# A change to a kernel

A Trainium2 kernel in raw Bass. Each change is traced through the code before it is run; then its result is given, and at the end why.

## The kernel

This version passes the check below. Parts that the changes do not touch are left out, as marked.

~~~python
from contextlib import ExitStack
import concourse.bass as bass
from concourse import mybir
ALU = mybir.AluOpType
ACT = mybir.ActivationFunctionType
AX = mybir.AxisListType
F32 = mybir.dt.float32
BF16 = mybir.dt.bfloat16
F16 = mybir.dt.float16
I32 = mybir.dt.int32
P = 128
N, D = 3125, 256
E = 50000
HID = 128
NB = -(-N // P)
TAIL = N - (NB - 1) * P
NPAD = NB * P
# ... lines 18 to 24 left out
NE = 8
# ... lines 26 to 41 left out
VG = -(-(N + GU) // P)
# ... lines 43 to 50 left out
CMPW = 8
assert STEPS == ET + VG - 1 and STEPS % (2 * CHK) == 0 and VG * P == CMPW * STEPS and RING % BT == 0
BIG = 1e38
SLOPE = 0.2
TJ = (2 * N + NE * (P - 1)) // P
GRP = 8
# ... lines 57 to 64 stand in the diff
assert NB == NG * GB
UE = 256
UT = -(-E // UE)
UG = 8
GRPS = -(-UT // UG)
VB = -(-(N + GRPS) // P)
# ... lines 71 to 73 left out
HOT = 3
PER = 4 * HOT
WK = -(-(UT + WN) // PER) * PER
KW = NB * WIN
ABLK = NB * P
MEMW = 53200
# ... lines 80 to 85 stand in the diff
    def value(self):
        return self.n if self.i is None else self.i * self.per + self.n
    def mark(self, ins):
        self.n += 1
        return ins.then_inc(self.sem, 1)
    def link(self, ins):
        self.mark(ins)
        self.eng.wait_ge(self.sem, self.value())
    def enter(self, i, per):
        self.i, self.per, self.first = i, per, self.n
# ... lines 96 to 99 left out
def build(nc, a, out):
    with ExitStack() as ctx:
        mem = ctx.enter_context(nc.sbuf_tensor("mem", [P, MEMW], F32))
        place = [0]
        def sb(name, shape, dt=F32, at=None):
            if at is not None:
                place[0] = at
            size = 1
            for n in shape[1:]:
                size *= n
            words = -(-size * mybir.dt.size(dt) // 4)
            ap = mem[0:shape[0], place[0]:place[0] + words]
            place[0] += words
            assert place[0] <= MEMW, (name, place[0])
            if dt != F32:
                ap = ap.bitcast(dt)[:, 0:size]
            names = ["a", "b", "c", "d"][:len(shape) - 1]
            return ap if len(names) == 1 else ap.rearrange("p (" + " ".join(names) + ") -> p " + " ".join(names), **dict(zip(names, shape[1:])))
        def row():
            return -(-place[0] // LINE) * LINE
        def sem(name):
            return ctx.enter_context(nc.semaphore(name))
        units = nc.dram_tensor("units", (UT, UE), I32).ap()
        table3 = nc.dram_tensor("table3", (NPAD, ROW), F32).ap()
        table_d = nc.dram_tensor("table_d", (DUMP + NPAD, HEADS), F32).ap()
        xn_d = nc.dram_tensor("xn_d", (NPAD, XROW), F32).ap()
        eps = sb("eps", [P, 1])
        one = sb("one", [P, 1])
        iotaP = sb("iotaP", [P, 1])
# ... lines 129 to 133 left out
        iotaC = sb("iotaC", [P, P])
# ... lines 135 to 138 left out
        zeros = sb("zeros", [P, KW], BF16, at=place[0] - 2 * HID)
        place[0] += 2 * HID - KW // 2
        RPX = sb("RPX", [P, NB], I32)
        TID = sb("TID", [P, 2, EC], I32)
# ... lines 143 to 155 left out
        base = place[0]
# ... lines 157 to 170 left out
        RG = sb("RG", [P, WK + 2 * LINE], I32, at=row())
        iotaH = sb("iotaH", [P, KW], F16)
        assert place[0] <= second + NB * 3 * HID // 2
        SI2 = sb("SI2", [P, 2, UE], I32, at=base)
        DI2 = sb("DI2", [P, 2, UE], I32)
# ... lines 176 to 179 left out
        SRCI = sb("SRCI", [P, WK, 2], I32)
        SLI = sb("SLI", [P, WK, 2], I32)
# ... lines 182 to 184 left out
        WI = sb("WI", [P, WK], I32)
        iotaV = sb("iotaV", [P, VB * P])
        CMPV = sb("CMPV", [P, 2, VB * P], BF16)
        CMPD = sb("CMPD", [P, 2, NPAD], BF16)
        EL2 = sb("EL2", [P, 2], I32)
        EP2 = sb("EP2", [P, 2], I32)
# ... lines 191 to 196 left out
        tcI = sb("tcI", [P, 2], I32)
        tcS = sb("tcS", [P, 2], I32)
        tcM = sb("tcM", [P, 2], I32)
        tcO = sb("tcO", [P, 2])
        DMC = sb("DMC", [P, 3])
        TDI = sb("TDI", [P, NB], I32)
# ... lines 203 to 208 left out
        ROWS = sb("ROWS", [P, NB, UE], I32)
        LT = sb("LT", [P, GB, UE])
        XL = sb("XL", [P, NB, D])
        XTL = sb("XTL", [P, 2, NPAD])
# ... lines 213 to 221 left out
        X = sb("X", [P, NB, D], at=base)
# ... lines 223 to 225 left out
        IDX = sb("IDX", [P, STEPS], I32)
        DLOC = sb("DLOC", [P, STEPS])
        RG2 = sb("RG2", [P, STEPS], I32, at=row())
# ... lines 229 to 245 left out
        XTF = sb("XTF", [P, NB * ROW])
        XT = XTF[:, 0:2 * NPAD].rearrange("p (k n) -> p k n", k=2)
# ... lines 248 to 252 left out
        ring = sb("ring", [P, RING, ROW], at=ringAt)
# ... lines 254 to 270 left out
        SI = sb("SI", [P, EC, P], I32, at=late)
        DI = sb("DI", [P, EC, P], I32)
        SF = sb("SF", [P, EC, P])
        DF = sb("DF", [P, EC, P])
        S = sb("S", [P, EC, STEPS])
# ... lines 276 to 278 left out
        WIB = sb("WIB", [P, STEPS], I32)
        EPI = sb("EPI", [P, EC], I32)
        ENI = sb("ENI", [P, EC], I32)
        ELI = sb("ELI", [P, EC], I32)
        EPV = sb("EPV", [P, EC], I32)
        EPU = sb("EPU", [P, 1], I32)
# ... lines 285 to 317 left out
        topf = sb("topf", [P, NE])
        sel = sb("sel", [NE, 3])
        gate = sb("gate", [P, 2, NE])
        gbbc = sb("gbbc", [P, NE])
        b1r32 = sb("b1r32", [NE * FC, P])
        CW = sb("CW", [P, NB, NE])
# ... lines 324 to 331 stand in the diff
        ringf = shared
        ohf = OH[:, :, :, :].rearrange("p h s n -> p (h s n)")
        GT = ringf[:, 0:NB * NE * NE].rearrange("p (b e j) -> p b e j", e=NE, j=NE)
        EQ = ringf[:, NB * NE * NE:2 * NB * NE * NE].rearrange("p (b e j) -> p b e j", e=NE, j=NE)
        o = 2 * NB * NE * NE
        def over(size):
            nonlocal o
            o += size
            return ringf[:, o - size:o]
        RK = over(NB * NE).rearrange("p (b e) -> p b e", e=NE)
        SELB = over(NB * NE // 2).bitcast(BF16)
        TEF = over(TJ)
        TEI = over(TJ).bitcast(I32)
        sizes = over(NE)
        sizesI = over(NE).bitcast(I32)
        ntiles = over(NE)
        upto = over(NE)
        POS = over(NB * 2).rearrange("p (b s) -> p b s", s=2)
        POSI = over(NB * 2).bitcast(I32).rearrange("p (b s) -> p b s", s=2)
        valid = over(1)
        early = TEF[:, 0:NE]
        PAIR = 2 * NB
        iotaF = over(P // 2).bitcast(F16)
        LOI = over(PAIR).bitcast(I32)
        HII = over(PAIR).bitcast(I32)
        LOH = over(PAIR).bitcast(F16).rearrange("p (m e) -> p m e", e=2)
        HIH = over(PAIR).bitcast(F16).rearrange("p (m e) -> p m e", e=2)
        IDXT = over(TJ).bitcast(I32)
# ... lines 360 to 365 stand in the diff
        assert o <= 8192
        HIT = GT.rearrange("p b e j -> p (b e j)")[:, 0:PAIR * TJ // 2].bitcast(BF16).rearrange("p (m n) -> p m n", n=TJ)
        VALS = XTF[:, 0:PAIR * TJ].bitcast(BF16).rearrange("p (m w n) -> p m w n", w=2, n=TJ)
        TOT = GT.rearrange("p b e j -> p (b e j)")[:, 0:NB * NE]
        INCL = GT.rearrange("p b e j -> p (b e j)")[:, NB * NE:2 * NB * NE]
        OFF = GT.rearrange("p b e j -> p (b e j)")[:, 2 * NB * NE:3 * NB * NE]
        SLOT = EQ.rearrange("p b e j -> p (b e j)")[:, 0:NB * NE].rearrange("p (b e) -> p b e", e=NE)
        SLOTM = EQ.rearrange("p b e j -> p (b e j)")[:, NB * NE:2 * NB * NE].rearrange("p (b e) -> p b e", e=NE)
        TCMP = EQ.rearrange("p b e j -> p (b e j)")[:, 2 * NB * NE:2 * NB * NE + TJ * NE].rearrange("p (t e) -> p t e", e=NE)
        W2A = [ohf.rearrange("p (e d) -> p e d", e=NE)] + [hf[:, c * NE * D:(c + 1) * NE * D].rearrange("p (e d) -> p e d", e=NE) for c in range(FC - 1)]
        XST = LOTW[:, 0:XBUF * XROW].rearrange("p (u d) -> p u d", d=XROW)
        XSTT = XTF[:, 768:1280].rearrange("p (u k n) -> p u k n", u=2, k=2)
        HTT = XTF[:, 1280:2304].rearrange("p (u f n) -> p u f n", u=2, f=FC)
        YST = XTF[:, 4864:4864 + YBUF * D].rearrange("p (u d) -> p u d", d=D)
# ... lines 380 to 387 left out
        consts = sem("consts")
# ... lines 389 to 426 left out
        inv_done = sem("inv_done")
        experts_in = sem("experts_in")
        b2_in = sem("b2_in")
        xs_in = [sem(f"xs_in{u}") for u in range(XBUF // 2)]
        tile_t_ps = sem("tile_t_ps")
        tile_x_ready = sem("tile_x_ready")
        first_in = [sem(f"first_in{u}") for u in range(2)]
        tile_h_ps = sem("tile_h_ps")
        tile_h_ready = sem("tile_h_ready")
        tile_y_ps = sem("tile_y_ps")
# ... lines 437 to 443 stand in the diff
        std2_ready = sem("std2_ready")
        ln2_ready = sem("ln2_ready")
        tr2_ready = sem("tr2_ready")
        xt2_ready = sem("xt2_ready")
        h3_ps = sem("h3_ps")
        h3_ready = sem("h3_ready")
# ... lines 450 to 457 left out
        ad_clear = sem("ad_clear")
# ... lines 459 to 519 left out
        def _(sp):
# ... lines 521 to 530 left out
                else:
                    sp.dma_start(XL[:, g * GB:NB - 1, :], a["x"][g * GB * P:(NB - 1) * P, :].rearrange("(b p) d -> p b d", p=P)).then_inc(x_in[g], 16)
                    sp.dma_start(XL[0:TAIL, NB - 1, :], a["x"][(NB - 1) * P:N, :]).then_inc(x_in[g], 16)
            sp.wait_ge(edges_in, 16 * 8)
            sp.dma_start(units[0:P, :], DI2[:, 0, :]).then_inc(units_out, 16)
            sp.dma_start(units[P:UT, :], DI2[0:UT - P, 1, :]).then_inc(units_out, 16)
# ... lines 537 to 543 stand in the diff
            sp.wait_ge(agg_ps, VB + 4)
            for g in range(NG):
                if g < NG - 1:
                    sp.dma_start(X[:, g * GB:(g + 1) * GB, :], a["x"][g * GB * P:(g + 1) * GB * P, :].rearrange("(b p) d -> p b d", p=P)).then_inc(x_in[g], 16)
                else:
                    sp.dma_start(X[:, g * GB:NB - 1, :], a["x"][g * GB * P:(NB - 1) * P, :].rearrange("(b p) d -> p b d", p=P)).then_inc(x_in[g], 16)
                    sp.dma_start(X[0:TAIL, NB - 1, :], a["x"][(NB - 1) * P:N, :]).then_inc(x_in[g], 16)
# ... lines 551 to 580 left out
            taken = [sp.alloc_register(f"taken{k}") for k in range(2)]
            sp.load(taken, topi[0:1, 0:2])
            for k in range(2):
                e = sp.snap(taken[k], min_val=0, max_val=NE - 1)
                sp.dma_start(W1E[:, k, :, :], ff0["W1"].rearrange("e (k p) f -> p e k f", p=P)[:, bass.ds(e, 1), :, :]).then_inc(w_ready[k], 16)
                sp.dma_start(W2E[:, k, :, :], ff0["W2"].rearrange("e (c p) d -> p e c d", p=P)[:, bass.ds(e, 1), :, :]).then_inc(w_ready[k], 16)
# ... lines 587 to 603 left out
            for c in range(len(CH)):
                sp.wait_ge(x_ready, 2 * NG + c + 1)
                if c < len(CH) - 1:
                    sp.dma_start(out[C0[c] * P:(C0[c] + CH[c]) * P, :].rearrange("(b p) d -> p b d", p=P), X[:, C0[c]:C0[c] + CH[c], :]).then_inc(out_in, 16)
                else:
                    sp.dma_start(out[C0[c] * P:N, :], X[0:TAIL, C0[c], :]).then_inc(out_in, 16)
                sp.wait_ge(ln3_ready, c + 1)
                sp.dma_start(xn_d[C0[c] * P:(C0[c] + CH[c]) * P, 0:D].rearrange("(b p) d -> p b d", p=P), XN[:, C0[c]:C0[c] + CH[c], :]).then_inc(xn_out, 16)
            for c in range(1, FC):
                sp.dma_start(W2A[c], ff1["W2"][:, c * P:(c + 1) * P, :].rearrange("e p d -> p e d")).then_inc(experts_in, 16)
            sp.wait_ge(routed, 1)
            sp.dma_start(xn_d[:, D:XROW].rearrange("(b p) e -> p b e", p=P), CW[:, :, :]).then_inc(xn_out, 16)
# ... lines 616 to 622 stand in the diff
            pool.memset(DI2[:, :, :], PADROW).then_inc(pads, 1)
            pool.memset(EP2[:, :], PADROW).then_inc(pads, 1)
            pool.wait_ge(pads, 3)
            pool.memset(EP2[0:1, 0:1], 0).then_inc(pads, 1)
            pool.memset(XL[:, NB - 1, :], 0.0).then_inc(pads, 1)
            pool.iota(iotaC[:, :], [[1, P]], base=0, channel_multiplier=0, allow_small_or_imprecise_dtypes=True).then_inc(consts, 1)
            pool.iota(iotaP[:, :], [[0, 1]], base=0, channel_multiplier=1, allow_small_or_imprecise_dtypes=True).then_inc(consts, 1)
            pool.iota(tc2[:, :], [[P, 2]], base=0, channel_multiplier=1, allow_small_or_imprecise_dtypes=True).then_inc(consts, 1)
            pool.iota(tc2m[:, :], [[P, 2]], base=-1, channel_multiplier=1, allow_small_or_imprecise_dtypes=True).then_inc(consts, 1)
            pool.iota(iotaV[:, :], [[1, VB * P]], base=0, channel_multiplier=0, allow_small_or_imprecise_dtypes=True).then_inc(consts, 1)
            pool.iota(DMC[:, :], [[-P, 3]], base=2 * P + 1, channel_multiplier=1, allow_small_or_imprecise_dtypes=True).then_inc(consts, 1)
            pool.iota(DV[:, :], [[P, NB]], base=0, channel_multiplier=1, allow_small_or_imprecise_dtypes=True).then_inc(consts, 1)
            pool.iota(iotaH[:, :], [[1, KW]], base=0, channel_multiplier=0, allow_small_or_imprecise_dtypes=True).then_inc(consts, 1)
            pool.iota(tcol[:, :], [[P, EC]], base=0, channel_multiplier=1, allow_small_or_imprecise_dtypes=True).then_inc(consts, 1)
            pool.memset(zeros[:, :], 0.0).then_inc(consts, 1)
            pool.memset(eps[:, :], EPS).then_inc(consts, 1)
            pool.memset(one[:, :], 1.0).then_inc(consts, 1)
            pool.memset(ones1[:, :], 1.0).then_inc(consts, 1)
            pool.memset(RP[:, NB:NB + 1], float(UT * UE)).then_inc(consts, 1)
            pool.memset(identX[:, :], 0.0).then_inc(consts, 1)
            pool.memset(identb[:, :], 0.0).then_inc(consts, 1)
            pool.memset(SH1[:, :], 0.0).then_inc(consts, 1)
            pool.memset(SH2[:, :], 0.0).then_inc(consts, 1)
            pool.wait_ge(consts, 18)
            for sq, off, n in ((identX, 1, P + 1), (identb, 0, P), (SH1, -1, P), (SH2, P - 1, P)):
                pool.affine_select(out=sq[:, :], in_=sq[:, :], compare_op=ALU.not_equal, fill=1.0, base=off,
                                   pattern=[[-1, n]], channel_multiplier=1).then_inc(consts, 1)
            pool.wait_ge(units_out, 32)
            pool.wait_ge(units_ready, 2)
            for b in range(NB):
                pool.indirect_dma_start(ROWS[:, b, :], None, units[:, :],
                                        bass.IndirectOffsetOnAxis(ap=TDI[:, b:b + 1], axis=0)).then_inc(row_in[b // GB], 16)
            pool.iota(TID[:, 0, :], [[P, EC]], base=0, channel_multiplier=1).then_inc(gat_consts, 1)
            pool.iota(TID[:, 1, :], [[P, EC]], base=-1, channel_multiplier=1).then_inc(gat_consts, 1)
            pool.iota(DMG[:, :], [[-P, 2]], base=P + 1, channel_multiplier=1, allow_small_or_imprecise_dtypes=True).then_inc(gat_consts, 1)
# ... lines 658 to 663 left out
            for n in range(2):
                for v in range(VB):
                    if n * VB + v >= 2:
                        pool.wait_ge(picked, n * VB + v - 1)
                    if n == 1 and v == 11:
                        pool.wait_ge(agg_ps, VB + 10)
                        pool.memset(SI[:, :, :], 0).then_inc(plan_pads, 1)
                        pool.memset(DI[:, :, :], NPAD - 1).then_inc(plan_pads, 1)
                        pool.memset(EPI[:, :], NPAD - 1).then_inc(plan_pads, 1)
                        pool.memset(ENI[:, :], NPAD - 1).then_inc(plan_pads, 1)
                        pool.memset(EPU[:, :], 1 << 20).then_inc(plan_pads, 1)
                        pool.iota(iotaK[:, :], [[1, STEPS]], base=0, channel_multiplier=0, allow_small_or_imprecise_dtypes=True).then_inc(gat_consts, 1)
# ... lines 676 to 678 left out
                    for j in (1, 2):
                        ins = pool.tensor_scalar(CV[:, (n * VB + v) % 2, j, :], iotaC[:, :], DM[:, j, v:v + 1], None, ALU.is_equal)
                    ins.then_inc(pick_ready, 1)
            pool.wait_ge(picked, 2 * VB)
            pool.wait_ge(o_ps, NB)
            pool.memset(TRI[:, :], 1.0).then_inc(consts, 1)
            pool.memset(ones[:, :], 1.0).then_inc(consts, 1)
# ... lines 686 to 694 stand in the diff
                for b in range(C0[c], C0[c] + CH[c]):
                    pool.indirect_dma_start(table_d[:, :], bass.IndirectOffsetOnAxis(ap=RPX[:, b:b + 1], axis=0), H[:, b, D + HEADS:ROW], None).then_inc(ad_out, 16)
            pool.wait_ge(t_out, 16 * len(CH))
            for c in range(EC):
                pool.indirect_dma_start(ADF[:, c, :], None, table3[:, :],
                                        bass.IndirectOffsetOnAxis(ap=DI[:, c, 0:1], axis=0)).then_inc(first_ad, 16)
            for t in range(ET):
# ... lines 702 to 705 left out
                pool.indirect_dma_start(ring[:, t % RING, :], None, table3[:, :],
                                        bass.IndirectOffsetOnAxis(ap=IDX[:, t:t + 1], axis=0)).then_inc(row_in[t // BT % (RING // BT)], 16)
# ... lines 708 to 710 left out
            for b in range(NB):
                for j in range(2):
                    ins = pool.tensor_scalar(CVA[:, b, j, :], iotaC[:, :], DMV[:, 1 - j, b + j:b + j + 1], None, ALU.is_equal)
# ... lines 714 to 722 left out
                    pool.wait_ge(own_scaled, c + 1)
                    pool.tensor_tensor(rows, rows, biasbc[:, :].unsqueeze(1).broadcast_to([P, n, D]), ALU.add).then_inc(self_done, 1)
            def fetch_rows(j):
                if j >= XBUF:
                    pool.wait_ge(tile_t_ps, j - XBUF + 1)
# ... lines 728 to 739 stand in the diff
                fetch_rows(j)
            pool.wait_ge(inv_done, 2)
            pool.wait_ge(out_in, 16 * len(CH))
            pool.wait_ge(ad_clear, 32)
            for j in range(TJ):
                add_rows(j)
                if j + XBUF < TJ:
                    fetch_rows(j + XBUF)
        @block.scalar
        def _(act):
# ... lines 750 to 755 left out
            act.wait_ge(consts, CONSTS)
# ... lines 757 to 788 left out
            def window_pair(bank, to):
                return (adj[:, to:to + ABLK] if isinstance(to, int) else adj[:, bass.ds(to, ABLK)]).rearrange("p (h v) -> p h v", h=NB)[:, :, 0:2 * WIN].rearrange("p h (w v) -> p h w v", w=2),                     flat[:, bass.ds(bank, 1024)].rearrange("p (w n) -> p w n", w=2)[:, :, 0:KW].rearrange("p w (h v) -> p h w v", h=NB)
            EV = PER // 2
            regs = [act.alloc_register(f"act_w{u}") for u in range(4 * EV)]
            for i in range(WK // PER):
                if i % 2 == 0:
                    n = min(2 * EV, WK // 2 - i * EV)
                    act.load(regs[0:n], RG[64:65, i * EV:i * EV + n])
                    act.load(regs[2 * EV:2 * EV + n], RG[96:97, i * EV:i * EV + n])
                for u in range(EV):
                    bank = act.snap(regs[i % 2 * EV + u], min_val=0, max_val=6 * 512)
                    to = act.snap(regs[(2 + i % 2) * EV + u], min_val=0, max_val=(VB - 1) * ABLK + P - 2 * WIN)
# ... lines 801 to 864 left out
            pool_of = regs + [act.alloc_register(f"act_s{u}") for u in range(4 * CHK - 4 * EV)]
            step_regs = [[pool_of[(2 * i + n) * CHK:(2 * i + n + 1) * CHK] for n in range(2)] for i in range(2)]
            def fetch(q, n):
                row = (34, 96)[n]
                if q < STEPS // CHK:
                    act.load(step_regs[q % 2][n], RG2[row:row + 1, q * CHK:(q + 1) * CHK])
            def take_step(k):
# ... lines 872 to 875 left out
                bank = act.snap(step_regs[q % 2][0][u], min_val=0, max_val=3 * 512)
                to = act.snap(step_regs[q % 2][1][u], min_val=0, max_val=(VG - 1) * ROW)
# ... lines 878 to 880 left out
                act.activation(Uf[:, bass.ds(to, ROW)], flat[:, bass.ds(bank, ROW)], ACT.Copy).then_inc(st_out, 1)
# ... lines 882 to 917 left out
            for c in range(len(CH) + 1):
# ... lines 919 to 926 left out
                if c < len(CH):
                    act.wait_ge(shift_ready, c + 1)
                    for b in range(C0[c], C0[c] + CH[c]):
                        ins = act.activation(XN[:, b, :], X[:, b, :], ACT.Identity, bias=shift[:, b:b + 1], scale=rstd[:, b:b + 1])
# ... lines 931 to 937 left out
            regs = [pool_of[i * GRP:(i + 1) * GRP] for i in range(2)]
            def expert_of(j):
                return act.snap(regs[j // GRP % 2][j % GRP], min_val=0, max_val=NE - 1)
            def fetch_first(j):
                if j % GRP == 0:
                    act.load(regs[j // GRP % 2], TEI[0:1, j:j + GRP])
                act.dma_start(W1T[:, j % 2, :, :], a["L1_ffn_W1"].rearrange("e (k p) f -> p e k f", p=P)[:, bass.ds(expert_of(j), 1), :, :]).then_inc(first_in[j % 2], 16)
            fetch_first(0)
            fetch_first(1)
            for j in range(TJ):
                act.wait_ge(tile_h_ps, j + 1)
                if j + 2 < TJ:
# ... lines 950 to 953 left out
                for f in range(FC):
                    act.activation(HTT[:, j % 2, f, :], ps[:, 2 + j % 2, f * P:(f + 1) * P], ACT.Gelu, bias=biasT[:, bass.ds(e * FC + f, 1)]).then_inc(tile_h_ready, 1)
        @block.tensor
        def _(pe):
            pe.sem_inc(step_ps, 4)
            pe.sem_inc(window_out, 2)
            pe.wait_ge(consts, CONSTS)
# ... lines 961 to 1005 left out
            for bank in (6, 7):
                pe.matmul(ps[:, bank, 0:KW], zeros[:, 0:P], zeros[:, :], start=True, stop=False, skip_group_check=True)
            pe.matmul(ps[:, 0, 0:KW], zeros[:, 0:P], zeros[:, :], start=True, stop=False, skip_group_check=True).then_inc(step_ps, 1)
            regs = [pe.alloc_register(f"pe_w{u}") for u in range(2 * PER)]
            front = 2 * LINE
            pe.load(regs[0:front], RG[0:1, 0:front])
            pe.load(regs[PER:PER + front], RG[32:33, 0:front])
            with pe.Fori(0, WK // PER) as i:
                for m in range(2 * HOT):
# ... lines 1015 to 1017 left out
                    for u in range(2):
                        bank = pe.snap(regs[2 * m + u], min_val=0, max_val=7 * 512)
                        clear = pe.snap(regs[PER + 2 * m + u], min_val=0, max_val=7 * 512)
                        for j in range(2):
                            c = 2 * u + j
                            ins = pe.matmul(flat[:, bass.ds(bank, KW)], OHS[:, h, c, :], KEYS[:, h, c, :], start=False, stop=False, skip_group_check=True)
# ... lines 1024 to 1026 left out
                        pe.matmul(flat[:, bass.ds(clear, KW)], zeros[:, 0:P], zeros[:, :], start=True, stop=False, skip_group_check=True)
                    if m == 0:
                        pe.load(regs[front:PER], RG[0:1, bass.ds(i * PER + front, PER - front)])
                    if m == 1:
                        pe.load(regs[PER + front:2 * PER], RG[32:33, bass.ds(i * PER + front, PER - front)])
                    if m == 3:
                        pe.load(regs[0:front], RG[0:1, bass.ds(i * PER + PER, front)])
                    if m == 4:
                        pe.load(regs[PER:PER + front], RG[32:33, bass.ds(i * PER + PER, front)])
# ... lines 1036 to 1194 left out
            more = [pe.alloc_register(f"pe_s{u}") for u in range(6 * CHK - 2 * PER)]
            pool_of = regs + more
            step_regs = [[pool_of[(3 * i + n) * CHK:(3 * i + n + 1) * CHK] for n in range(3)] for i in range(2)]
            def fetch(q, n):
                row = (0, 32, 33)[n]
                if q < STEPS // CHK:
                    pe.load(step_regs[q % 2][n], RG2[row:row + 1, q * CHK:(q + 1) * CHK])
            def steps(q):
# ... lines 1203 to 1206 left out
                for s in range(CHK):
                    k = q * CHK + s
                    slot = pe.snap(step_regs[q % 2][0][s], min_val=0, max_val=(RING - 1) * ROW)
                    bank = pe.snap(step_regs[q % 2][1][s], min_val=0, max_val=3 * 512)
                    clear = pe.snap(step_regs[q % 2][2][s], min_val=0, max_val=3 * 512)
                    if s % QT == 0:
                        pe.wait_ge(msg_ready, min(k // QT + 1, QUADS))
                    pe.matmul(flat[:, bass.ds(bank, ROW)], OH[:, q % 2, s, :], ringW[:, bass.ds(slot, ROW)], start=False, stop=False, skip_group_check=True).then_inc(st_ps, 1)
# ... lines 1215 to 1218 left out
                    pe.matmul(flat[:, bass.ds(clear, ROW)], zeroG[:, 0:P], zeroG[:, :], start=True, stop=False, skip_group_check=True)
# ... lines 1220 to 1297 left out
            for m in range(PAIR):
# ... lines 1299 to 1301 left out
                ins = pe.matmul(ps[:, 6, 0:2 * TJ], LOT[0:n, m, :], VALS[0:n, m, :, :].rearrange("p w n -> p (w n)"), start=(m == 0), stop=(m == PAIR - 1))
# ... lines 1303 to 1306 left out
            def tile_transpose(j):
                pe.wait_ge(xs_in[j % XBUF // 2], 32 * (j // XBUF + 1))
                if j >= 2:
                    pe.wait_ge(tile_x_ready, j - 1)
                for k in range(2):
                    ins = pe.transpose(ps[:, j % 2, k * P:(k + 1) * P], XST[:, j % XBUF, k * P:(k + 1) * P], ident[:, :])
# ... lines 1313 to 1323 left out
            regs = pool_of[0:GRP]
            def tile_second(j):
                if j % GRP == 0:
                    pe.load(regs, TEI[0:1, j:j + GRP])
                e = pe.snap(regs[j % GRP], min_val=0, max_val=NE - 1)
                pe.wait_ge(tile_h_ready, FC * (j + 1))
                if j >= 2:
                    pe.wait_ge(tile_y_ready, j - 1)
                for c in range(FC):
                    ins = pe.matmul(ps[:, 4 + j % 2, 0:D], HTT[:, j % 2, c, :], W2A[c].rearrange("p e d -> p (e d)")[:, bass.ds(e * D, D)], start=(c == 0), stop=(c == FC - 1))
                ins.then_inc(tile_y_ps, 1)
            tile_transpose(0)
            for j in range(TJ):
                tile_first(j)
                if j + 1 < TJ:
# ... lines 1339 to 1341 left out
            tile_second(TJ - 1)
        @block.vector
        def _(dve):
# ... lines 1345 to 1351 left out
            dve.wait_ge(consts, CONSTS)
# ... lines 1353 to 1357 left out
            ch.link(dve.tensor_scalar(tcO[:, :], tcI[:, :], 0.0, 8192.0, ALU.is_gt, ALU.mult))
# ... lines 1359 to 1361 left out
            for c in range(2):
                ch.mark(dve.tensor_scalar(CMPD[:, c, :], iotaV[:, 0:NPAD], ELD[:, c:c + 1], None, ALU.is_gt))
            ch.mark(dve.tensor_tensor(PV[:, :], EP2[:, :], tcO[:, :], ALU.add))
            dve.wait_ge(dve_op, ch.value())
            dve.nop().then_inc(units_ready, 1)
# ... lines 1367 to 1373 left out
            ch.link(dve.tensor_scalar(TDF[:, :], ps[:, 6, 0:NB], float(UT - 1), None, ALU.min))
# ... lines 1375 to 1385 left out
            dve.nop().then_inc(units_ready, 1)
# ... lines 1387 to 1404 left out
            ch.link(dve.scalar_tensor_tensor(KEYF[:, :, :], WKF[:, :].unsqueeze(2).broadcast_to([P, WK, 2]), -float(WIN),
                                             ps[:, 2:4, 0:WK].rearrange("p j k -> p k j"), ALU.mult, ALU.add))
            dve.nop().then_inc(units_ready, 1)
            ch.mark(dve.tensor_copy(SLO[:, :, :, :], SLI[:, :, :].unsqueeze(3).broadcast_to([P, WK, 2, 2])))
            ch.mark(dve.tensor_scalar(TMPK[:, :, :], KEYF[:, :, :], 0.0, 8192.0, ALU.is_lt, ALU.mult))
            ch.link(dve.tensor_scalar(FARK[:, :, :], KEYF[:, :, :], float(WIN), 8192.0, ALU.is_ge, ALU.mult))
# ... lines 1411 to 1432 left out
            ch.link(dve.scalar_tensor_tensor(RG[r, m], RG[r, m], float(ABLK), WI[r, m], ALU.mult, ALU.add))
            dve.nop().then_inc(units_ready, 1)
            for g in range(NG):
# ... lines 1436 to 1438 left out
                ch.link(dve.tensor_reduce(CNT[:, gs], LT[:, :, :], AX.X, ALU.add))
            ch.link(dve.scalar_tensor_tensor(RP[:, 0:NB], TDF[:, :], float(UE), CNT[:, :], ALU.mult, ALU.add))
            dve.nop().then_inc(deg_ready, 1)
# ... lines 1442 to 1445 left out
            ch.link(dve.scalar_tensor_tensor(CNT[:, :], DV[:, :], float(DUMP), RP[:, 0:NB], ALU.add, ALU.subtract))
# ... lines 1447 to 1467 left out
            dve.nop().then_inc(deg_ready, 1)
            keys = KEYH[:, :, :, :].rearrange("p k j e -> p (k j) e")
            slo = SLO[:, :, :, :].rearrange("p k j e -> p (k j) e")
            with dve.Fori(0, WK // PER) as i:
                for m in range(2 * HOT):
                    h = m % HOT
                    dve.wait_ge(step_ps, i * PER + (2 * m + 1))
                    at = bass.ds(i * (2 * PER) + 4 * m, 4)
                    dve.tensor_tensor(OHS[:, h, :, :].rearrange("p c (n e) -> p c n e", e=2), iotaH[:, 0:P].rearrange("p (n e) -> p n e", e=2).unsqueeze(1).broadcast_to([P, 4, P // 2, 2]),
                                      slo[:, at, :].unsqueeze(2).broadcast_to([P, 4, P // 2, 2]), ALU.is_equal).then_inc(hot_src[h], 1)
                    dve.tensor_tensor(KEYS[:, h, :, :].rearrange("p c (n e) -> p c n e", e=2), iotaH[:, :].rearrange("p (n e) -> p n e", e=2).unsqueeze(1).broadcast_to([P, 4, KW // 2, 2]),
                                      keys[:, at, :].unsqueeze(2).broadcast_to([P, 4, KW // 2, 2]), ALU.is_equal).then_inc(hot_key[h], 1)
            dve.wait_ge(w_in, 32)
            dve.wait_ge(ad_clear, 32)
            def gather_parts(n, v):
# ... lines 1483 to 1485 left out
                dve.tensor_reduce(AGG[:, (n * VB + v) % 2, :], ps[:, (n * VB + v) % 2, 0:3 * HID].rearrange("p (t n) -> p n t", t=3), AX.X, ALU.add).then_inc(agg_sb, 1)
# ... lines 1487 to 1503 left out
            for j in range(1, EC * P // RING + 1):
                ch.link(dve.tensor_scalar(SLT[:, :], tcol[:, :], float(RING * j), float(RING), ALU.is_ge, ALU.mult))
                ch.link(dve.tensor_tensor(SLC[:, :], SLC[:, :], SLT[:, :], ALU.subtract))
            ch.mark(dve.tensor_scalar(SLC[:, :], SLC[:, :], float(ROW), None, ALU.mult))
            ch.link(dve.tensor_scalar(SLT[:, 0:1], iotaP[:, :], 34.0, None, ALU.is_equal))
            ch.mark(dve.scalar_tensor_tensor(endc[:, 2:3], iotaP[:, :], -32.0, SLT[:, 0:1], ALU.add, ALU.add))
            ch.mark(dve.tensor_scalar(endc[:, 3:4], iotaP[:, :], float(TAIL), None, ALU.is_lt))
            ch.mark(dve.tensor_scalar(endc[:, 1:2], iotaP[:, :], float(VG - 1), -BIG, ALU.is_ge, ALU.mult))
            ch.link(dve.tensor_copy(TID[:, 0, 0:1], iotaP[:, :]))
            ch.link(dve.tensor_scalar(TID[:, 0, 0:1], TID[:, 0, 0:1], TU - 1, None, ALU.bitwise_and))
            ch.mark(dve.tensor_scalar(endc[:, 0:1], TID[:, 0, 0:1], float(TU - 1), None, ALU.is_equal))
# ... lines 1515 to 1520 left out
            def finish2(b):
                if b % GB == 0:
                    g = b // GB
                    dve.wait_ge(x_in[g], 64 if g == NG - 1 else 32)
                    xg = X[:, g * GB:(g + 1) * GB, :]
                    ch.link(dve.tensor_tensor(xg, xg, b2bc[:, :].unsqueeze(1).broadcast_to([P, GB, D]), ALU.add))
                dve.wait_ge(o_ps, b + 1)
                dve.scalar_tensor_tensor(X[:, b, :], ps[:, 2 + b % 2, 0:D], dinv[:, b:b + 1], X[:, b, :], ALU.mult, ALU.add).then_inc(o_taken, 1)
            def stats_of(b):
                dve.wait_ge(o_taken, b + 1)
                ch.mark(dve.bn_stats(stats1[:, b, :], X[:, b, :]))
# ... lines 1532 to 1559 left out
            def plan_rows():
                ch.link(dve.tensor_tensor(PV1[:, :], EPU[:, :], iotaP[:, :], ALU.add))
                ch.link(dve.tensor_scalar(PVI[:, :], iotaC[:, 0:CMPW], -float(STEPS), PV1[:, 0:1], ALU.mult, ALU.add))
                ch.link(dve.tensor_scalar(PVN[:, :], PVI[:, :], -1.0, None, ALU.add))
                for marks, at, op in ((CGE, PVI, ALU.is_ge), (CEQ, PVI, ALU.is_equal), (CEN, PVN, ALU.is_equal)):
# ... lines 1565 to 1567 left out
                dve.nop().then_inc(plan_ready, 1)
# ... lines 1569 to 1595 left out
            dve.nop().then_inc(var_ready, 1)
            dve.nop().then_inc(x_ready, NG)
# ... lines 1598 to 1600 left out
            for c in range(len(CH)):
                for b in range(C0[c], C0[c] + CH[c]):
                    ins = dve.tensor_scalar(XN[:, b, :], X[:, b, :], mv1[:, b, 0:1], rstd[:, b:b + 1], ALU.subtract, ALU.mult)
# ... lines 1604 to 1618 left out
            ch.link(dve.tensor_reduce(mean[:, :], msum[:, :, :], AX.X, ALU.add))
            dve.tensor_scalar(mean[:, :], mean[:, :], 1.0 / N, None, ALU.mult).then_inc(mean_ready, 1)
            dve.wait_ge(logits_ps, 1)
            def softmax(n, w):
                ch.link(dve.tensor_reduce(rs[:, 12:13], rt[:, 2 * n, 0:w], AX.X, ALU.max))
# ... lines 1624 to 1629 left out
            ch.link(dve.tensor_scalar(rt[:, 6, :], rt[:, 1, :], float(N), None, ALU.mult))
# ... lines 1631 to 1636 left out
            dve.nop().then_inc(route_done, 1)
            ch.link(dve.tensor_copy(topf[:, :], topi[:, :]))
            softmax(2, 2)
            ch.link(dve.tensor_scalar(sel[:, 0:2], topf[0:NE, 0:2], iotaP[0:NE, 0:1], None, ALU.is_equal))
# ... lines 1641 to 1647 left out
            ch.link(dve.scalar_tensor_tensor(DLOC[:, :], BLK[:, :], -float(P), ps[:, 3, 0:STEPS], ALU.mult, ALU.add))
# ... lines 1649 to 1654 left out
            dve.nop().then_inc(target_ready, 1)
            for g in range(NG):
                xg = X[:, g * GB:(g + 1) * GB, :]
# ... lines 1658 to 1663 left out
            ch.mark(dve.tensor_scalar(RG2[w, :], BLK[w, :], float(ROW), None, ALU.mult))
            dve.wait_ge(dve_op, ch.value())
            dve.nop().then_inc(rg_ready, 1)
            dve.wait_ge(att_in, 64)
            for n in range(2):
                ch.link(dve.tensor_tensor(WA[:, :, :], WG[:, :, 0:D], attbc[:, n:n + 1, :].broadcast_to([P, 2, D]), ALU.mult))
                ch.link(dve.tensor_reduce(WG[:, :, D + n * HEADS:D + (n + 1) * HEADS], WA[:, :, :].rearrange("p k (h c) -> p k h c", c=HC), AX.X, ALU.add))
            dve.nop().then_inc(wg_ready, 1)
# ... lines 1672 to 1683 left out
            for c in range(len(CH)):
# ... lines 1685 to 1700 left out
                ch.link(dve.tensor_tensor(X[:, bs, :], X[:, bs, :], HN[:, bs, :], ALU.add))
                scales(X, blocks, 2 * c + 2)
                for b in blocks:
                    ins = dve.tensor_scalar(XN[:, b, :], X[:, b, :], mv[:, b, 0:1], rstd[:, b:b + 1], ALU.subtract, ALU.mult)
# ... lines 1705 to 1708 left out
            dve.nop().then_inc(x_ready, NG)
# ... lines 1710 to 1721 left out
            dve.nop().then_inc(fill_ready, 1)
            iotaQ = ps[:, 7, 0:P]
            PR = ps[:, 6, BT * HEADS:2 * BT * HEADS].rearrange("p (t h) -> p t h", h=HEADS)
            ch.link(dve.tensor_copy(iotaQ, iotaC[:, :]))
            def hots(q):
                if q >= 2:
                    dve.wait_ge(st_ps, (q - 1) * CHK)
                dve.tensor_tensor(OH[:, q % 2, :, :], iotaQ.unsqueeze(1).broadcast_to([P, CHK, P]),
                                  DLOC[:, q * CHK:(q + 1) * CHK].unsqueeze(2).broadcast_to([P, CHK, P]), ALU.is_equal).then_inc(hot_ready, 1)
# ... lines 1731 to 1772 left out
            def row_maxima(initial):
                for h in range(HEADS):
                    v = ps[0:VG, 4, h * P:(h + 1) * P]
                    ch.mark(dve.tensor_tensor_scan(SV[:, 0, h, :], NFV[:, 0:P], v, initial(0, h), ALU.add, ALU.max))
                    back = ps[0:VG, 4, (h + 1) * P - 1:(h * P - 1 if h else None):-1]
                    ch.mark(dve.tensor_tensor_scan(SV[:, 1, h, ::-1], NFV[:, P:0:-1], back, initial(1, h), ALU.add, ALU.max))
# ... lines 1779 to 1795 left out
            dve.nop().then_inc(small_ready, 1)
# ... lines 1797 to 1801 left out
            def shares():
# ... lines 1803 to 1809 left out
                dve.nop().then_inc(self_in, 1)
# ... lines 1811 to 1822 left out
            def join(c):
# ... lines 1824 to 1841 left out
                dve.scalar_tensor_tensor(X[:, bs, :], hg, 0.0, X[:, bs, :], ALU.max, ALU.add).then_inc(x_ready, 1)
                dve.wait_ge(x_ready, 2 * NG + c + 1)
                blocks = range(C0[c], C0[c] + n)
                for b in blocks:
                    ch.mark(dve.bn_stats(stats[:, b, :], X[:, b, :]))
# ... lines 1847 to 1853 left out
                scale_rows(m)
            shares()
            for c in range(len(CH)):
                join(c)
            shifts(len(CH) - 1)
            dve.wait_ge(ln3_ready, len(CH))
# ... lines 1860 to 1866 stand in the diff
            ch.link(dve.tensor_tensor(CW[:, :, :], ps[:, 6, 0:NB * NE].rearrange("p (b e) -> p b e", e=NE), gbbc[:, :].unsqueeze(1).broadcast_to([P, NB, NE]), ALU.add))
            ch.link(dve.tensor_reduce(rstd[:, :], CW[:, :, :], AX.X, ALU.max))
            dve.tensor_tensor(CW[:, :, :], CW[:, :, :], rstd[:, :].unsqueeze(2).broadcast_to([P, NB, NE]), ALU.subtract).then_inc(exp_in, 1)
            dve.wait_ge(exp_out, 4)
            ch.link(dve.tensor_reduce(rstd[:, :], CW[:, :, :], AX.X, ALU.add))
            ch.link(dve.reciprocal(rstd[:, :], rstd[:, :]))
            ch.link(dve.tensor_tensor(CW[:, :, :], CW[:, :, :], rstd[:, :].unsqueeze(2).broadcast_to([P, NB, NE]), ALU.mult))
            def best(of, chosen):
                ch.link(dve.tensor_reduce(rstd[:, :], of, AX.X, ALU.max))
                ch.link(dve.tensor_tensor(chosen, of, rstd[:, :].unsqueeze(2).broadcast_to([P, NB, NE]), ALU.is_equal))
                ch.link(dve.tensor_tensor(chosen, chosen, early.unsqueeze(1).broadcast_to([P, NB, NE]), ALU.mult))
                ch.link(dve.tensor_reduce(rstd[:, :], chosen, AX.X, ALU.max))
                ch.link(dve.tensor_tensor(chosen, chosen, rstd[:, :].unsqueeze(2).broadcast_to([P, NB, NE]), ALU.is_equal))
# ... lines 1880 to 1890 left out
            ch.link(dve.tensor_scalar(sizesI, INCL.rearrange("p (e b) -> p e b", **by_e)[:, :, NB - 1], float(P - 1), None, ALU.add))
            ch.link(dve.tensor_scalar(sizesI, sizesI, 7, None, ALU.arith_shift_right))
            ch.link(dve.tensor_copy(ntiles, sizesI))
            ch.link(dve.tensor_tensor_scan(upto, keep[:, :, 1], ntiles, 0.0, ALU.mult, ALU.add))
            ch.link(dve.tensor_tensor(sizes, upto, ntiles, ALU.subtract))
            ch.link(dve.tensor_scalar(sizes, sizes, float(P), None, ALU.mult))
# ... lines 1897 to 1899 left out
            for s, far in ((1, None), (0, FAR)):
# ... lines 1901 to 1904 left out
                ch.link(dve.tensor_reduce(POS[:, :, s], SLOTM, AX.X, ALU.min if far else ALU.max))
# ... lines 1906 to 1912 left out
            for m0 in range(0, PAIR, CUT):
                ms = slice(m0, min(m0 + CUT, PAIR))
                n = ms.stop - m0
                ch.mark(dve.tensor_tensor(LOT[:, ms, :].rearrange("p m (n e) -> p m n e", e=2), iotaF.rearrange("p (n e) -> p n e", e=2).unsqueeze(1).broadcast_to([P, n, P // 2, 2]),
                                          LOH[:, ms, :].unsqueeze(2).broadcast_to([P, n, P // 2, 2]), ALU.is_equal))
                ch.link(dve.tensor_tensor(HIT[:, ms, :].rearrange("p m (n e) -> p m n e", e=2), iotaF[:, 0:TJ].rearrange("p (n e) -> p n e", e=2).unsqueeze(1).broadcast_to([P, n, TJ // 2, 2]),
                                          HIH[:, ms, :].unsqueeze(2).broadcast_to([P, n, TJ // 2, 2]), ALU.is_equal))
                ch.mark(dve.tensor_scalar(VALS[:, ms, 0, :], HIT[:, ms, :], rowP[:, 0:1], None, ALU.mult))
                ch.mark(dve.tensor_tensor(VALS[:, ms, 1, :], HIT[:, ms, :], rowB[:, ms].unsqueeze(2).broadcast_to([P, n, TJ]), ALU.mult))
                dve.wait_ge(dve_op, ch.value())
                dve.nop().then_inc(inv_ready, 1)
            ch.link(dve.tensor_tensor(TCMP, upto.unsqueeze(1).broadcast_to([P, TJ, NE]), iotaC[:, 0:TJ].unsqueeze(2).broadcast_to([P, TJ, NE]), ALU.is_le))
            ch.link(dve.tensor_reduce(TEF, TCMP, AX.X, ALU.add))
# ... lines 1926 to 1944 stand in the diff
                if j == 0:
# ... lines 1946 to 1955 stand in the diff
                    tile_enter(j + 1)
                if j:
                    tile_leave(j - 1)
            tile_leave(TJ - 1)
_INS = ["x", "src", "dst", "L0_gnn_W1", "L0_gnn_b1", "L0_gnn_W2", "L0_gnn_b2", "L0_ffn_Wr", "L0_ffn_br", "L0_ffn_W1", "L0_ffn_b1",
        "L0_ffn_W2", "L0_ffn_b2", "L0_ffn_gamma", "L0_ffn_beta", "L1_gnn_W", "L1_gnn_att_src", "L1_gnn_att_dst", "L1_gnn_bias",
        "L1_ffn_gate_w", "L1_ffn_gate_b", "L1_ffn_W1", "L1_ffn_b1", "L1_ffn_W2", "L1_ffn_b2"]
def kernel(**inputs):
# ... lines 1964 to 1972 left out
    out = nc.dram_tensor("out_dram", (OUTR, D), F32, kind="ExternalOutput").ap()
    build(nc, aps, out)
    return run(nc, [arrays], core_ids=[0]).results[0]["out_dram"][:N]
~~~

## The check

Each version is built for the chip and then run in the instruction-level simulator with its race detector on. The run must end, and the outputs must be finite and agree with the reference within bounds. A version can fail by a data race, a semaphore race, a deadlock, NaN or inf, wrong values, a read of memory that it has not written, or a refusal by the build. The simulator fills memory that was never written with NaN and refuses most reads of bytes that still belong to an earlier tile. The race detector takes semaphore waits and drains, with what follows from them, as order. Queue order serves between TensorE's matmuls and transposes, except in the row-tile case below; on another engine it does not order a compute instruction's write after an earlier compute instruction's read, whatever the distance. It also counts as data races, when nothing orders them, two engines on one PSUM bank and 32-partition quadrant, reads included; two matmuls from different row tiles of one tiling mode into one bank and quadrant; and two Pool instructions in which different Q7 cores both read or both write the same 16 partitions, the cores being counted from each operand's start partition. A wait on an engine's compute instruction covers its earlier compute instructions. Most reads of SBUF or PSUM bytes last written under another tensor's name are refused, padding included.

## Change 1, to the kernel above

~~~diff
--- before.py
+++ after.py
@@ -57,8 +57,9 @@
 CUT = 26
 XBUF = 12
 XROW = D + NE
-YBUF = 4
-OUTR = NPAD + P
+YBUF = 3
+PBUF = 4
+OUTR = NPAD + YBUF * P
 assert TJ % GRP == 0
 FAR = 65536.0
 CAP = float(-(-N * 5 // (4 * NE)))
@@ -80,6 +81,8 @@
 LINE = 4
 DONE = WK // 2 + 3
 CONSTS = 22
+def added(j):
+    return 16 * (j // YBUF + 1)
 class Chain:
     def __init__(self, eng, sem):
         self.eng, self.sem, self.n, self.i, self.per = eng, sem, 0, None, 0
@@ -324,8 +327,8 @@
         TRI = sb("TRI", [P, P], BF16)
         ones = sb("ones", [P, P], BF16)
         rowP = sb("rowP", [P, 1])
-        dumpP = sb("dumpP", [P, 1])
-        PROB = sb("PROB", [P, YBUF, NE])
+        DUMPS = sb("DUMPS", [P, TJ])
+        PROB = sb("PROB", [P, PBUF, NE])
         keep = sb("keep", [P, NE, NB])
         xnf = XN[:, :, :].rearrange("p b n -> p (b n)")
         hf = H[:, :, :].rearrange("p b n -> p (b n)")
@@ -360,6 +363,9 @@
         TOKEN = over(TJ)
         NONE = over(TJ)
         OUTI = over(TJ).bitcast(I32)
+        FIRST = over(TJ)
+        OTHER = over(2 * TJ).rearrange("p (n j) -> p n j", n=2)
+        LAND = over(2 * TJ).bitcast(I32).rearrange("p (n j) -> p n j", n=2)
         rowB = over(PAIR)
         LOTW = over(PAIR * P // 2)
         LOT = LOTW.bitcast(BF16).rearrange("p (m n) -> p m n", n=P)
@@ -437,7 +443,8 @@
         tile_y_ready = sem("tile_y_ready")
         prob_ready = sem("prob_ready")
         out_in = sem("out_in")
-        out_added = sem("out_added")
+        free_to_add = sem("free_to_add")
+        out_added = [sem(f"out_added{u}") for u in range(YBUF)]
         att_in = sem("att_in")
         wg_ready = sem("wg_ready")
         var2_ready = sem("var2_ready")
@@ -537,7 +544,7 @@
             sp.wait_ge(window_out, 20)
             clear = (DUMP + NPAD) * HEADS // (P * P)
             sp.dma_start(table_d.rearrange("(p k w) h -> p k (w h)", p=P, k=clear), zeros[:, 0:2 * P].bitcast(F32).unsqueeze(1).broadcast_to([P, clear, P])).then_inc(ad_clear, 16)
-            sp.dma_start(out[NPAD:OUTR, :].rearrange("p (k w) -> p k w", k=2), zeros[:, 0:2 * P].bitcast(F32).unsqueeze(1).broadcast_to([P, 2, P])).then_inc(ad_clear, 16)
+            sp.dma_start(out[NPAD:OUTR, :].rearrange("(p r) d -> p (r d)", p=P).rearrange("p (k w) -> p k w", k=2 * YBUF), zeros[:, 0:2 * P].bitcast(F32).unsqueeze(1).broadcast_to([P, 2 * YBUF, P])).then_inc(ad_clear, 16)
             sp.wait_ge(picked, VB)
             sp.dma_start(W2[:, :], a["L0_gnn_W2"]).then_inc(w_in, 16)
             sp.dma_start(b2bc[:, :], a["L0_gnn_b2"].partition_broadcast(P)).then_inc(w_in, 16)
@@ -616,7 +623,8 @@
             sp.wait_ge(xn_out, 16 * (len(CH) + 1))
             sp.dma_start(b2all, ff1["b2"].rearrange("e d -> (e d)").partition_broadcast(P)).then_inc(b2_in, 16)
             sp.wait_ge(out_in, 16 * len(CH))
-            sp.wait_ge(out_added, 16 * TJ)
+            for u in range(YBUF):
+                sp.wait_ge(out_added[u], added(TJ - 1 - (TJ - 1 - u) % YBUF))
         @block.gpsimd
         def _(pool):
             pool.memset(SI2[:, :, :], 0).then_inc(pads, 1)
@@ -686,9 +694,12 @@
             pool.memset(keep[:, :, :], 1.0).then_inc(consts, 1)
             pool.wait_ge(consts, CONSTS + 3)
             pool.memset(keep[:, :, 0:1], 0.0).then_inc(consts, 1)
+            for u in range(YBUF):
+                n = len(range(u, TJ, YBUF))
+                pool.iota(DUMPS[:, u:TJ:YBUF], [[0, n]], base=NPAD + 1 + u * P, channel_multiplier=1, allow_small_or_imprecise_dtypes=True).then_inc(consts, 1)
             pool.affine_select(out=TRI[:, :], in_=TRI[:, :], compare_op=ALU.is_gt, fill=0.0, base=0,
                                pattern=[[1, P]], channel_multiplier=-1).then_inc(consts, 1)
-            pool.wait_ge(consts, CONSTS + 5)
+            pool.wait_ge(consts, CONSTS + 5 + YBUF)
             pool.wait_ge(ad_clear, 32)
             for c in range(len(CH)):
                 pool.wait_ge(h3_ready, C0[c] + CH[c])
@@ -728,12 +739,25 @@
                     pool.wait_ge(prob_ready, j - XBUF + 1)
                 pool.indirect_dma_start(XST[:, j % XBUF, :], None, xn_d[:, :],
                                         bass.IndirectOffsetOnAxis(ap=IDXT[:, j:j + 1], axis=0)).then_inc(xs_in[j % XBUF // 2], 16)
+            lands = [[pool.alloc_register(f"pool_l{n}_{u}") for u in range(GRP)] for n in range(YBUF - 1)]
+            count = pool.alloc_register("pool_count")
+            least = pool.alloc_register("pool_least")
             def add_rows(j):
+                if j % GRP == 0:
+                    for n in range(YBUF - 1):
+                        pool.load(lands[n], LAND[0:1, n, j:j + GRP])
+                for n in range(min(YBUF - 1, j)):
+                    back = j - 1 - n
+                    if back < YBUF:
+                        pool.wait_ge(out_added[back], added(back))
+                    else:
+                        pool.reg_alu(count, lands[n][j % GRP], added(back - YBUF), ALU.add)
+                        pool.reg_alu(least, count, added(0), ALU.max)
+                        pool.wait_ge(out_added[back % YBUF], pool.snap(least, min_val=added(0), max_val=added(back)))
+                pool.sem_inc(free_to_add, 1)
                 pool.wait_ge(tile_y_ready, j + 1)
-                if j:
-                    pool.wait_ge(out_added, 16 * j)
                 pool.indirect_dma_start(out[:, :], bass.IndirectOffsetOnAxis(ap=OUTI[:, j:j + 1], axis=0), YST[:, j % YBUF, :], None,
-                                        compute_op=ALU.add).then_inc(out_added, 16)
+                                        compute_op=ALU.add).then_inc(out_added[j % YBUF], 16)
             pool.wait_ge(xn_out, 16 * (len(CH) + 1))
             pool.wait_ge(inv_done, 1)
             for j in range(XBUF):
@@ -1860,7 +1884,6 @@
             ch.mark(dve.tensor_copy(iotaF, iotaC[:, :]))
             ch.mark(dve.tensor_scalar(valid, iotaP[:, :], float(TAIL), None, ALU.is_lt))
             ch.mark(dve.tensor_scalar(rowP[:, :], iotaP[:, :], 1.0, None, ALU.add))
-            ch.mark(dve.tensor_scalar(dumpP[:, :], iotaP[:, :], float(NPAD + 1), None, ALU.add))
             ch.mark(dve.tensor_scalar(early, iotaC[:, 0:NE], -1.0, float(NE), ALU.mult, ALU.add))
             ch.mark(dve.tensor_copy(rowB.rearrange("p (b s) -> p b s", s=2), iotaC[:, 0:NB].unsqueeze(2).broadcast_to([P, NB, 2])))
             dve.wait_ge(gate_ps, 1)
@@ -1926,19 +1949,25 @@
             ch.mark(dve.tensor_scalar(TEI, TEF, float(NE - 1), None, ALU.min))
             dve.wait_ge(dve_op, ch.value())
             dve.nop().then_inc(routed, 1)
+            ch.link(dve.tensor_tensor(TCMP, TCMP, ntiles.unsqueeze(1).broadcast_to([P, TJ, NE]), ALU.mult))
+            ch.link(dve.tensor_reduce(FIRST, TCMP, AX.X, ALU.add))
+            for n in range(2):
+                ch.mark(dve.scalar_tensor_tensor(OTHER[:, n, :], FIRST, float(n + 1), iotaC[:, 0:TJ], ALU.add, ALU.is_gt))
             dve.wait_ge(inv_ps, 1)
             ch.link(dve.tensor_copy(TEF, ps[:, 6, 0:TJ]))
             ch.link(dve.scalar_tensor_tensor(TOKEN, ps[:, 6, TJ:2 * TJ], float(P), TEF, ALU.mult, ALU.add))
             dve.tensor_scalar(IDXT, TOKEN, -1.0, 0.0, ALU.add, ALU.max).then_inc(inv_done, 1)
-            ch.link(dve.tensor_scalar(NONE, TOKEN, 0.0, dumpP[:, 0:1], ALU.is_equal, ALU.mult))
-            dve.scalar_tensor_tensor(OUTI, TOKEN, -1.0, NONE, ALU.add, ALU.add).then_inc(inv_done, 1)
+            ch.link(dve.scalar_tensor_tensor(NONE, TOKEN, 0.0, DUMPS, ALU.is_equal, ALU.mult))
+            ch.mark(dve.tensor_scalar(LAND, OTHER, 16.0, None, ALU.mult))
+            ch.link(dve.scalar_tensor_tensor(OUTI, TOKEN, -1.0, NONE, ALU.add, ALU.add))
+            dve.nop().then_inc(inv_done, 1)
             dve.wait_ge(experts_in, 16 * FC)
             regs = [[dve.alloc_register(f"dve_e{i}_{u}") for u in range(GRP)] for i in range(2)]
             def tile_enter(j):
                 if j % GRP == 0:
                     dve.load(regs[j // GRP % 2], TEI[0:1, j:j + GRP])
                 dve.wait_ge(tile_t_ps, j + 1)
-                dve.tensor_copy(PROB[:, j % YBUF, :], XST[:, j % XBUF, D:XROW]).then_inc(prob_ready, 1)
+                dve.tensor_copy(PROB[:, j % PBUF, :], XST[:, j % XBUF, D:XROW]).then_inc(prob_ready, 1)
                 dve.tensor_copy(XSTT[:, j % 2, :, :].rearrange("p k n -> p (k n)"), ps[:, j % 2, 0:D]).then_inc(tile_x_ready, 1)
             def tile_leave(j):
                 e = dve.snap(regs[j // GRP % 2][j % GRP], min_val=0, max_val=NE - 1)
@@ -1946,10 +1975,10 @@
                     dve.wait_ge(b2_in, 16)
                 dve.wait_ge(tile_y_ps, j + 1)
                 if j >= YBUF:
-                    dve.wait_ge(out_added, 16 * (j - YBUF + 1))
+                    dve.wait_ge(out_added[j % YBUF], added(j - YBUF))
                 ch.link(dve.tensor_tensor(YST[:, j % YBUF, :], ps[:, 4 + j % 2, 0:D], b2all[:, bass.ds(e * D, D)], ALU.add))
                 dve.wait_ge(prob_ready, j + 1)
-                dve.tensor_scalar(YST[:, j % YBUF, :], YST[:, j % YBUF, :], PROB[:, j % YBUF, bass.ds(e, 1)], None, ALU.mult).then_inc(tile_y_ready, 1)
+                dve.tensor_scalar(YST[:, j % YBUF, :], YST[:, j % YBUF, :], PROB[:, j % PBUF, bass.ds(e, 1)], None, ALU.mult).then_inc(tile_y_ready, 1)
             tile_enter(0)
             for j in range(TJ):
                 if j + 1 < TJ:
~~~

### Trace

1. The diff, hunk by hunk.
   - Constants: YBUF goes 4 to 3, PBUF=4 is new, OUTR becomes 3200+384=3584. `added(j)` is new.
   - SBUF: `dumpP` [P,1] becomes `DUMPS` [P,TJ]; PROB uses PBUF. FIRST, OTHER and LAND are added to the overlay.
   - Semaphores: `free_to_add`, and `out_added` as a list of three.
   - SP: the dump clear is reshaped and the final waits are split.
   - Pool: three iotas, one wait count, new waits in `add_rows`.
   - DVE: the `dumpP` line goes; FIRST, OTHER, LAND, NONE and the second inv_done increment are new. PROB indices and the YST wait change.

2. Constants. TJ=(6250+1016)//128=56, NB=25, NPAD=3200. 56%8=0 holds. YST now ends at 4864+768=5632, inside its former range.

3. Does the overlay still satisfy `assert o <= 8192`? GT and EQ take 3200, RK 200, SELB 100, TEF and TEI 112, the four 8-word rows 32, POS and POSI 100, valid 1: 3745. iotaF 64, LOI/HII/LOH/HIH 200, IDXT 56: 4065. TOKEN, NONE, OUTI 168: 4233. New: 56+112+112=280: 4513. rowB 50, LOTW 3200: 7763. The assertion holds. XST needs 12*264=3168 of LOTW's 3200. LAND lies at 4401 to 4513, before LOTW, so neither XST nor LOT overwrites it.

4. DUMPS adds 55 words (220 bytes) ahead of PROB and keep, and keep is the last allocation there. The full sum cannot be formed, since many allocations are left out. DUMPS is now written by Pool in the same stretch as TRI, ones and keep, after `picked` 2*VB and `o_ps` NB. Its words 129 to 185 from TRI fall inside the old TRI-to-keep span, of which words 129 to 162 were not written that early before. Older overlays there, and under keep's new last 55 words, are on unseen lines.

5. The iotas. n=len(range(u,56,3)) is 19, 19, 18, the lengths of `DUMPS[:, u:TJ:YBUF]`. Values are 3201+128u+p. The consts count: 22 at CONSTS, three memsets 25, keep column 26, iotas 29, affine_select 30. Pool's wait is CONSTS+5+3=30, the whole count. Could a reader proceed on an old CONSTS+5? No such reader is printed. Pool waits for 30 before it issues the table_d scatters, and everything downstream of those scatters follows it, so late reads of keep and DUMPS are ordered through Pool.

6. The clear. out[3200:3584] has 384 rows; `(p r) d` with p=128 gives r=3, 768 columns; k=6 gives w=128. The source is 256 bf16 as 128 fp32, broadcast to [128,6,128]. Shapes match, and ad_clear still reaches 32.

7. DVE values. TCMP is (upto_e <= j); times ntiles and summed it is the first tile of j's expert. The preceding TEF reduce is linked, so the in-place multiply is ordered, and the FIRST reduce is linked. OTHER[n][j]=(FIRST+n+1 > j), meaning that tile j-1-n lies before FIRST. With FIRST=7: j=7 gives 1,1; j=8 gives 0,1; j=9 gives 0,0. LAND is 16 times that, written as int32. OTHER's marks are covered by the link on the TEF copy. LAND's mark precedes OUTI's link, whose wait covers it, and only then does the nop raise inv_done to 2. IDXT's increment is earlier and covered too. Pool waits for 2 before its first load of LAND.

8. OUTI for an empty slot is -1+3201+128u+p = 3200+128u+p; its maximum is 3583, inside OUTR. Tiles j, j-1, j-2 use different dump strips, so padding rows do not meet.

9. `add_rows` by hand.
   - j=0: no slot waits.
   - j=1: out_added[0] >= 16.
   - j=2: tiles 1 and 0, both 16.
   - j=3: tiles 2 and 1, 16 each; tile 0 through tile_y_ready, because `tile_leave(3)` waits for out_added[0] >= 16.
   - j=4, n=0: back=3, count=added(0)+LAND = 16 or 32, on slot 0.
   - j=30: back=29 gives added(26)=144 or 160 on slot 2; back=28 gives added(25)=144 or 160 on slot 1; tile 27 landed through the YST wait of 160 on slot 0.
   - j=55: back=54 gives 288 or 304.

   The snap bounds cover both values. Register-valued waits already occur as `step_ps` waits inside Fori.

10. Can two overlapping accumulates be in flight? The Trainium skill's DMA page says nothing holds bytes between an accumulate's read and write, so shared rows need a semaphore. Tiles of different experts can share a token, and LAND=16 orders them. Tiles of one expert hold different tokens. Tile j-3 and older have landed. Would the detector treat the whole of `out` as one range? The table_d scatters are issued back to back without waits among them in the passing kernel, which supports judging scatters by actual rows, though those do not accumulate.

11. Can mixed increments meet one wait? Slot u's DMA for tile j is issued after tile_y_ready j+1, which follows DVE's wait for added(j-3). Only one DMA per semaphore is in flight, so partial counts never combine, as the DMA page's warning on shared semaphores requires. Waiting for added(back-3) is already satisfied even if back is partly complete.

12. YST reuse: slot j%3 is rewritten after out_added[j%3] >= added(j-3), so DMA j-3 has read it. PROB: enter(j+1) overwrites slot (j-3)%4, read in leave(j-3). The link in leave(j-2) waits on a later DVE instruction and covers that read. At the first reuse, enter(4) comes after leave(1), whose link covers leave(0).

13. Progress: DVE at tile j needs add j-3; Pool needs tile j and earlier adds. No cycle forms; fetch_rows keeps its waits. `free_to_add` has no waiter and reaches 56.

14. SP's end: u=0 takes tile 54, 304; u=1 takes tile 55, 304; u=2 takes tile 53, 288. These equal 19, 19 and 18 adds, so no wait is unreachable and all adds are covered.

15. No printed line yields a fault. The riskiest new access is the accumulate of tile j beside j-1 and j-2. It is closed by the LAND-dependent wait, disjoint tokens within an expert and separate dump strips. What remains open is the unseen layout around DUMPS and keep, unseen consts waits, and the detector's treatment of accumulating scatters. The forecast is a pass.

Verdict before the run: it passes the check (chance of passing: 77 in 100).

### Result

The version passed the check. It also gave the right result on a Trainium2 chip.

## Why change 1 passed

A near version failed with a data race:

~~~text
RaceCondition: Single-core race (core 0)
READ(out_dram) without proper synchronization with prior op WRITE(out_dram) that updates out_added0 to 288, but this READ only waited on out_added0 >= 272. Both are SDMA packets (numbered per (queue, engine) ring, over the whole run, in the order their producers registered them): prior is packet #552 on SWDGE queue 0 (qPoolDynamic) engine 0; current is packet #553 on SWDGE queue 0 (qPoolDynamic) engine 0: same ring (engine 0), but no packet from #552 up to (not including) #553 carries DMB, and a bit on the later packet itself orders nothing before it. Remedy: DMB on the earlier packet (or one  [cut]
[cut]
~~~

From that version to this one (the hunks that bear on the fault; 2 others are left out):

~~~diff
--- before.py
+++ after.py
@@ -60,5 +60,5 @@
 YBUF = 3
 PBUF = 4
-OUTR = NPAD + P
+OUTR = NPAD + YBUF * P
 assert TJ % GRP == 0
 FAR = 65536.0
@@ -328,5 +328,5 @@
         ones = sb("ones", [P, P], BF16)
         rowP = sb("rowP", [P, 1])
-        dumpP = sb("dumpP", [P, 1])
+        DUMPS = sb("DUMPS", [P, TJ])
         PROB = sb("PROB", [P, PBUF, NE])
         keep = sb("keep", [P, NE, NB])
@@ -544,5 +545,5 @@
             clear = (DUMP + NPAD) * HEADS // (P * P)
             sp.dma_start(table_d.rearrange("(p k w) h -> p k (w h)", p=P, k=clear), zeros[:, 0:2 * P].bitcast(F32).unsqueeze(1).broadcast_to([P, clear, P])).then_inc(ad_clear, 16)
-            sp.dma_start(out[NPAD:OUTR, :].rearrange("p (k w) -> p k w", k=2), zeros[:, 0:2 * P].bitcast(F32).unsqueeze(1).broadcast_to([P, 2, P])).then_inc(ad_clear, 16)
+            sp.dma_start(out[NPAD:OUTR, :].rearrange("(p r) d -> p (r d)", p=P).rearrange("p (k w) -> p k w", k=2 * YBUF), zeros[:, 0:2 * P].bitcast(F32).unsqueeze(1).broadcast_to([P, 2 * YBUF, P])).then_inc(ad_clear, 16)
             sp.wait_ge(picked, VB)
             sp.dma_start(W2[:, :], a["L0_gnn_W2"]).then_inc(w_in, 16)
@@ -694,7 +695,10 @@
             pool.wait_ge(consts, CONSTS + 3)
             pool.memset(keep[:, :, 0:1], 0.0).then_inc(consts, 1)
+            for u in range(YBUF):
+                n = len(range(u, TJ, YBUF))
+                pool.iota(DUMPS[:, u:TJ:YBUF], [[0, n]], base=NPAD + 1 + u * P, channel_multiplier=1, allow_small_or_imprecise_dtypes=True).then_inc(consts, 1)
             pool.affine_select(out=TRI[:, :], in_=TRI[:, :], compare_op=ALU.is_gt, fill=0.0, base=0,
                                pattern=[[1, P]], channel_multiplier=-1).then_inc(consts, 1)
-            pool.wait_ge(consts, CONSTS + 5)
+            pool.wait_ge(consts, CONSTS + 5 + YBUF)
             pool.wait_ge(ad_clear, 32)
             for c in range(len(CH)):
@@ -1880,5 +1885,4 @@
             ch.mark(dve.tensor_scalar(valid, iotaP[:, :], float(TAIL), None, ALU.is_lt))
             ch.mark(dve.tensor_scalar(rowP[:, :], iotaP[:, :], 1.0, None, ALU.add))
-            ch.mark(dve.tensor_scalar(dumpP[:, :], iotaP[:, :], float(NPAD + 1), None, ALU.add))
             ch.mark(dve.tensor_scalar(early, iotaC[:, 0:NE], -1.0, float(NE), ALU.mult, ALU.add))
             ch.mark(dve.tensor_copy(rowB.rearrange("p (b s) -> p b s", s=2), iotaC[:, 0:NB].unsqueeze(2).broadcast_to([P, NB, 2])))
@@ -1954,5 +1958,5 @@
             ch.link(dve.scalar_tensor_tensor(TOKEN, ps[:, 6, TJ:2 * TJ], float(P), TEF, ALU.mult, ALU.add))
             dve.tensor_scalar(IDXT, TOKEN, -1.0, 0.0, ALU.add, ALU.max).then_inc(inv_done, 1)
-            ch.link(dve.tensor_scalar(NONE, TOKEN, 0.0, dumpP[:, 0:1], ALU.is_equal, ALU.mult))
+            ch.link(dve.scalar_tensor_tensor(NONE, TOKEN, 0.0, DUMPS, ALU.is_equal, ALU.mult))
             ch.mark(dve.tensor_scalar(LAND, OTHER, 16.0, None, ALU.mult))
             ch.link(dve.scalar_tensor_tensor(OUTI, TOKEN, -1.0, NONE, ALU.add, ALU.add))
~~~

Consecutive accumulates may be in flight together. `LAND` adds 16 to a wait only when the earlier tile lies before `FIRST`. Past the last used tile every `upto` is at most j, so `FIRST` is the total of `ntiles`. The wholly empty trailing tiles therefore look like one expert and do not wait for each other. Their rows all go to the dump area, so "different tokens" does not protect them.

The near version gave every tile the same 128 dump rows through `dumpP`. Its message shows a prior add that brings `out_added0` to 288, which is tile 51 (16*(17+1)), and a read that waited only for 272, the value without `LAND`. The later tile is not named; it is likely 52, and likely both are empty tiles.

Here `base=NPAD + 1 + u * P` and `DUMPS[:, u:TJ:YBUF]` give tiles j, j-1 and j-2 separate strips: 3200-3327, 3328-3455 and 3456-3583. `OUTR` and the clear cover all 384 rows. Tile j-3 shares the strip but has landed, through `dve.wait_ge(out_added[j % YBUF], added(j - YBUF))` and `tile_y_ready`.

The DMA page states the rule: wait for the earlier DMA's semaphore before an accumulate on the same bytes. The kernel before the change had one strip, protected by `pool.wait_ge(out_added, 16 * j)`.

The trace in hindsight. The forecast was right. Step 8 decided it, with step 9 supplying the landed tile j-3: strips of 128 rows up to 3583, rotated over three tiles. Step 10 names only tiles of real experts and never says that trailing empty tiles get `LAND` 0, though step 8 covers their rows. Its view that scatters are judged by actual rows was an inference from the `table_d` scatters; the pass bears it out for these accumulates. The doubts of steps 4 and 5, the layout around `DUMPS` and `keep` and unseen `consts` waits, rested on left-out lines; the pass settles that the checker finds no fault there.

To carry over. When a wait between accumulating scatters is made conditional on a group such as an expert, check the padding and the wholly empty trailing tiles separately: their dump rows must differ among all adds that can be in flight together.
